# A change to a kernel

A Trainium2 kernel in raw Bass. Each change is traced through the code before it is run; then its result is given, and at the end why.

## The inputs

From the reference program:

~~~python
kernel_name = 'mk_cond_resid_d2_seqx_r2_091e92'
~~~

The reference program's inputs, by name, type and shape:

~~~text
x: float32 [8, 512, 2048]
itok_B_4_50: int32 [8]
itok_B_0_7: int32 [8]
L0_cond_A: float32 [64, 2048, 16]
L0_cond_B: float32 [64, 16, 2048]
L1_cond_W: float32 [2048, 2048]
L1_cond_Wr: float32 [8, 2048]
L1_cond_A: float32 [8, 16, 2048]
L1_cond_B: float32 [8, 2048, 16]
~~~

## The kernel

This version passes the check below. Parts that the changes do not touch are left out, as marked.

~~~python
import concourse.bass as bass
from concourse import mybir
from contextlib import ExitStack
def adapted_moe_lora_kernel(nc, x, adapter_ids, language_ids, A0, B0, W, Wr, A, Bm, out):
    f32, f32r, i32, u32 = mybir.dt.float32, mybir.dt.float32r, mybir.dt.int32, mybir.dt.uint32
    ALU = mybir.AluOpType
    ACT = mybir.ActivationFunctionType
    P = 128
    NB, T, D = x.shape
    NAD, _, R = A0.shape
    E = Wr.shape[0]
    LANG_BIAS, SCALING = 5.0, 2.0
    KT = D // P
    TT = T // P
    ER = E * R
    NAUX = ER + E
    AW = NAUX + R
    ES = E + R
    LOW = 256
    CW = 512
    HT = T // 2
    HK = KT // 2
    HO = D // 2
    KP = HK // 2
    AG = D + NAUX
    assert NB * R == P and ER == P and KT == 16 and TT == 4 and D == 4 * CW
    NI = 7
    LORA = {1: (0, 0), 3: (1, 1), 4: (1, 2), 6: (0, 1)}
    PLAN = []
# ... lines 30 to 37 left out
    SLOTS0, SLOTS = 36, len(PLAN)
    RING, RAWS = 3, 4
    SR = 6
    t_scr = nc.dram_tensor("t_scr", (NI, 2, KP, P, 2, CW), f32, kind="Internal").ap()
    a_scr = nc.dram_tensor("a_scr", (2, P, AG), f32, kind="Internal").ap()
# ... lines 43 to 68 left out
    with ctx:
        def sem(name):
            return ctx.enter_context(nc.semaphore(name))
        def sb(name, shape, dt, c=ctx):
            return c.enter_context(nc.sbuf_tensor(name, shape, dt))
        ident = sb("ident", [P, P], f32)
        iota = sb("iota", [P, E], f32)
        bias = sb("bias", [P, NB, E], f32)
# ... lines 77 to 82 left out
        bt = sb("bt", [P, D], f32, s1)
        late = sb("late", [P, HO], f32, s1)
# ... lines 85 to 107 left out
        pb = ctx.enter_context(nc.psum_tensor("pb", [P, 8, CW], f32))
        ids = sb("ids", [1, NB], i32)
        lid = sb("lid", [P, NB], i32)
        lidf = sb("lidf", [P, NB], f32)
        ioi = sb("ioi", [P, E], i32)
        s2 = ExitStack()
        an = sb("an", [P, D], f32, s2)
        wrn = sb("wrn", [P, D], f32, s2)
        b0n = sb("b0n", [P, D], f32, s2)
        a0t = sb("a0t", [P, D], f32, s2)
        a0h = sb("a0h", [P, KT, P], f32r, s2)
        a0n = sb("a0n", [P, NB, KT, R], f32, s2)
# ... lines 120 to 122 left out
        a0l = sb("a0l", [P, KT, P], f32r, s2)
        a0p = sb("a0p", [P, KT, NB, R], f32, s2)
# ... lines 125 to 137 left out
        bn = ost[:, :, :].rearrange("p t n -> p (t n)").rearrange("p (e j r) -> p e j r", e=E, j=KT)
        bnj = xst[:, :, :, :].rearrange("p a t n -> p (a t n)").rearrange("p (j n) -> p j n", j=KT)
        arh = a0n[:, :, :, :].rearrange("p b j r -> p (b j r)")
        arl = a0p[:, :, :, :].rearrange("p j b r -> p (j b r)")
# ... lines 142 to 148 left out
        def four(b, q, half):
            return quarter(b, q)[:, 4 * half:4 * half + 4, :].rearrange("p k t -> p (k t)")
        c_pool, c_lang, c_ap, c_aph, c_apl, c_bp, c_bph, c_bpl = (
            sem(n) for n in ("c_pool", "c_lang", "c_ap", "c_aph", "c_apl", "c_bp", "c_bph", "c_bpl"))
        c_a0p, c_at, c_ac, c_ah, c_al, c_arh, c_ar = (
            sem(n) for n in ("c_a0p", "c_at", "c_ac", "c_ah", "c_al", "c_arh", "c_ar"))
        c_gm, c_gx, c_gh, c_bnj, c_bt, c_btc = (sem(n) for n in ("c_gm", "c_gx", "c_gh", "c_bnj", "c_bt", "c_btc"))
        d_ids, d_lid, d_a, d_wr, d_b0, d_a0, d_bn = (
            sem(n) for n in ("d_ids", "d_lid", "d_a", "d_wr", "d_b0", "d_a0", "d_bn"))
        d_b0s, d_as, d_gs, d_bt, d_btd, d_ar, d_ag, d_bc = (
            sem(n) for n in ("d_b0s", "d_as", "d_gs", "d_bt", "d_btd", "d_ar", "d_ag", "d_bc"))
        d_x0 = [sem(f"d_x0{n}") for n in range(4)]
        d_x = [sem(f"d_x{n}") for n in range(2)]
        d_raw = [sem(f"d_raw{n}") for n in range(RAWS)]
        d_ts, d_bs = sem("d_ts"), [sem(f"d_bs{n}") for n in range(2)]
        d_ost = [sem(f"d_ost{c}") for c in range(2)]
        d_u2 = [sem(f"d_u2{c}") for c in range(2)]
        d_u3 = [sem(f"d_u3{c}") for c in range(2)]
        c_x0 = [sem(f"c_x0{n}") for n in range(2)]
        c_tr, c_xc, c_xh, c_xl, c_ax = (sem(n) for n in ("c_tr", "c_xc", "c_xh", "c_xl", "c_ax"))
        c_dl, c_x1, c_h0, c_l0, c_add = (sem(n) for n in ("c_dl", "c_x1", "c_h0", "c_l0", "c_add"))
        c_sph, c_spl, c_wh, c_wl, c_used = (sem(n) for n in ("c_sph", "c_spl", "c_wh", "c_wl", "c_used"))
        c_wt, c_wc, c_id, c_t = (sem(n) for n in ("c_wt", "c_wc", "c_id", "c_t"))
        c_sum, c_eva, c_evd = (sem(n) for n in ("c_sum", "c_eva", "c_evd"))
        c_gp, c_ga, c_gd = (sem(n) for n in ("c_gp", "c_ga", "c_gd"))
# ... lines 174 to 181 left out
        def wait_evacuated(e, b, product, c):
# ... lines 183 to 185 left out
            elif product == 0:
# ... lines 187 to 189 left out
        def wait_used(e, g):
# ... lines 191 to 193 left out
            elif b == 0:
# ... lines 195 to 203 left out
        def x_turn(e, n, u):
# ... lines 205 to 208 left out
            if kp == 0:
                b = n - 1
                if q < 2:
                    if n == 2:
                        wait_used(e, SLOTS0 - 1)
# ... lines 214 to 220 left out
        def x_load(e, n, m, parts=range(4)):
            half, cols = m // 4, m % 4
            if n == 0:
                if m >= 4:
                    e.wait_ge(c_tr, 2 * m - 6)
            elif n == 1 and m < 2:
                e.wait_ge(c_bt, 4)
            elif n == 1 or (n == 2 and m < 2):
                if 0 in parts:
                    e.wait_ge(c_tr, 16 * n + 2 * m - 2)
            elif 0 in parts:
                e.wait_ge(c_xc, 16 * (n - 1) + 2 * m - 2)
            if n < 2:
                e.dma_start(x_place(n, m), x_v[n, half, :, :, cols * CW:(cols + 1) * CW])\
                 .then_inc(d_x[m % 2] if n else d_x0[m % 4], 16)
            else:
                for a in parts:
                    for k in range(4):
                        e.dma_start(x_block(m)[32 * a:32 * a + 32, :, k, :], x_b[n, half, cols, k, a])\
                         .then_inc(d_x[m % 2], 16)
# ... lines 241 to 249 left out
        def x_transpose(e, n, u):
# ... lines 251 to 261 left out
            elif u >= 2:
                wait_kept(e, 0, u - 2)
            for k in range(2):
                for t in range(2):
                    at = (u % 2 * 2 + k) * P
                    last = e.transpose(pb[:, x_bank(n, u), (2 * k + t) * P:(2 * k + t + 1) * P],
                                       x_place(n, m)[:, t, at:at + P], ident[:, :])
            last.then_inc(c_tr, 1)
        def x_keep_act(e, u):
            q, kp = x_unit(u)
            e.wait_ge(c_tr, u + 1)
            e.copy(two(0, q, kp), pb[:, x_bank(0, u), :]).then_inc(c_x0[0], 1)
# ... lines 274 to 277 left out
        def x_keep(e, n, u):
# ... lines 279 to 282 left out
            e.copy(two(n, q, kp), pb[:, x_bank(n, u), :]).then_inc(c_xc, 1)
# ... lines 284 to 287 left out
        def x_hi(e, n, u):
# ... lines 289 to 292 left out
            elif u >= 4:
# ... lines 294 to 296 left out
            e.copy(x_high(n, u).rearrange("p k t -> p (k t)"), two(n, q, kp)).then_inc(c_xh, 1)
        def x_lo(e, n, u):
            q, kp = x_unit(u)
            e.wait_ge(c_xh, 16 * n + u + 1)
            e.tensor_tensor(out=x_low(n, u).rearrange("p k t -> p (k t)"), in0=two(n, q, kp),
# ... lines 302 to 315 stand in the diff
            elif u == 8:
                e.wait_ge(c_gd, GD * n + 1)
            e.wait_ge(c_xl, 16 * n + u + 1)
            for k in range(2):
                cols = awb[:, q % 2 * HK + 2 * kp + k, :, :].rearrange("p s n -> p (s n)")
                for t in range(2):
# ... lines 322 to 324 left out
                    last = e.matmul(pb[:, aux_bank(n, u // 8) + t, 0:LOW], x_low(n, u)[:, k, toks], cols[:, 0:LOW],
                                    start=False, stop=u % 8 == 7 and k == 1)
            last.then_inc(c_ax, 1)
        def aux_low(e, n, half):
            e.wait_ge(c_ax, 16 * n + 8 * half + 8)
            if half == 0 and n:
                e.wait_ge(c_gp, GP * n)
            bank = aux_bank(n, half)
            e.copy(auxl[:, 2 * half:2 * half + 2, :], pb[:, bank:bank + 2, AW:2 * AW]).then_inc(c_ga, 1)
        def aux_sum(e, n, half):
            e.wait_ge(c_ga, GA * n + half + 1)
            bank = aux_bank(n, half)
            e.tensor_tensor(out=aux[:, 2 * half:2 * half + 2, :], in0=pb[:, bank:bank + 2, 0:AW],
                            in1=auxl[:, 2 * half:2 * half + 2, :], op=ALU.add).then_inc(c_gd, 1)
        def bx_hi(e, n):
            e.wait_ge(c_gd, GD * n + 2)
            e.copy(st48[:, :, 0:R].bitcast(f32r), aux[:, :, NAUX:AW]).then_inc(c_ga, 1)
            e.copy(st48[:, :, 2 * R:3 * R].bitcast(f32r), aux[:, :, NAUX:AW]).then_inc(c_ga, 1)
# ... lines 343 to 346 left out
        def bx_transpose(e, n):
# ... lines 348 to 351 left out
            for t in range(TT):
                last = e.transpose(pb[:, 6, t * P:(t + 1) * P], st48[:, t, :], ident[:, :])
            last.then_inc(c_gp, 1)
        def bx_keep(e, n):
# ... lines 356 to 358 left out
            e.copy(bxt[:, :], pb[:, 6, :]).then_inc(c_ga, 1)
        def aux_adapted(e, n):
# ... lines 361 to 365 left out
            for t in range(TT):
                last = e.matmul(pb[:, 4 + t // 2, t % 2 * NAUX:(t % 2 + 1) * NAUX], bxt[:, t * P:(t + 1) * P],
                                a0g[:, D:AG], start=True, stop=True)
            last.then_inc(c_gp, 1)
# ... lines 370 to 375 left out
        def top_two(e, n):
            e.wait_ge(c_gd, GD * n + 5)
            e.tensor_tensor(out=lg[:, :, :], in0=aux[:, :, ER:NAUX],
                            in1=bias[:, n:n + 1, :].to_broadcast([P, TT, E]), op=ALU.add).then_inc(c_gd, 1)
# ... lines 380 to 389 left out
        def gate_weights(e, n):
# ... lines 391 to 395 left out
            e.tensor_tensor(out=oh[:, :, :, :], in0=iota[:, :].unsqueeze(1).unsqueeze(1).to_broadcast([P, TT, 2, E]),
                            in1=ixf[:, :, :].unsqueeze(3).to_broadcast([P, TT, 2, E]), op=ALU.is_equal)\
# ... lines 398 to 403 left out
            e.tensor_tensor(out=ohw[:, :, :, :], in0=oh[:, :, :, :],
                            in1=wt2[:, :, :].unsqueeze(3).to_broadcast([P, TT, 2, E]), op=ALU.mult).then_inc(c_gd, 1)
# ... lines 406 to 414 left out
        def hg_transpose(e, n):
            e.wait_ge(c_gd, GD * n + 26)
            e.wait_ge(c_x1, 16 * n + 16)
            for t in range(TT):
                last = e.transpose(pb[:, 6, t * P:(t + 1) * P], hg[:, t, :], ident[:, :])
            last.then_inc(c_gp, 1)
        def hg_hi(e, n):
# ... lines 422 to 426 left out
            e.copy(hgh[:, :], pb[:, 6, :]).then_inc(c_ga, 1)
# ... lines 428 to 437 left out
        def delta(e, n, u):
# ... lines 439 to 454 left out
            for k in range(2):
                at = (q % 2 * HK + 2 * kp + k) * P
                last = e.matmul(pb[:, delta_bank(n, u), k * HT:(k + 1) * HT], a0g[:, at:at + P],
                                bxt[:, q // 2 * HT:(q // 2 + 1) * HT], start=True, stop=True)
            last.then_inc(c_dl, 1)
# ... lines 460 to 464 left out
        def first_hi(e, u):
# ... lines 466 to 471 left out
            if u == 8:
                e.wait_ge(d_ar, 48)
                e.wait_ge(d_as, 32)
            if u == 12:
                e.wait_ge(d_b0s, 32)
            e.copy(xh0[:, 2 * kp:2 * kp + 2, q, :], quarter(0, q)[:, 2 * kp:2 * kp + 2, :]).then_inc(c_h0, 1)
# ... lines 478 to 482 left out
        def add_s1(e, b, half):
            e.wait_ge(c_x1, 16 * b + 16)
            if b == 1:
                wait_used(e, SLOTS0 - 1)
# ... lines 487 to 506 left out
        def sum_hi(e, b, product, kp):
# ... lines 508 to 514 left out
            elif h < SR:
                wait_used(e, SLOTS0 - 1)
# ... lines 517 to 519 left out
            e.copy(sh[:, h % SR, :, :].rearrange("p k t -> p (k t)"), two(b, SUM_QUARTER[product], kp)).then_inc(c_sph, 1)
# ... lines 521 to 537 left out
        def first_load(e, g):
            c, k = divmod(g, 9)
            if g >= 2:
                if (g - 2) % 9 == 8:
                    e.wait_ge(c_wl, g - 1)
                else:
                    e.wait_ge(c_wt, 2 * w_number(g - 2) + 2)
            if g == 8:
                e.wait_ge(d_bt, 16)
            for w in range(2):
                if k == 8:
                    e.dma_start(raw[:, g % 2, 0, w * HT:(w + 1) * HT], bt_scr[:, w, c * HT:(c + 1) * HT])\
                     .then_inc(d_raw[g % 2], 16)
                else:
                    for h in range(2):
                        e.dma_start(w_raw(g)[:, 2 * w:2 * w + 2, h, :], raw_w[c, k, w, :, :, h, :])\
                         .then_inc(d_raw[g % 2], 16)
        def add_identity(e, g):
# ... lines 556 to 559 left out
            for h in range(2):
                block = w_raw(g)[:, 2 * h + k % 2, h, :]
                e.tensor_tensor(out=block, in0=block, in1=ident[:, :], op=ALU.add).then_inc(c_id, 1)
        def w_transpose(e, g, h):
            c, k = divmod(g, 9)
            w = w_number(g)
            if h == 0:
                e.wait_ge(d_raw[g % 2], raw_in(g))
                if k // 2 == c:
                    e.wait_ge(c_id, 4 * c + 2 * (k % 2) + 2)
            if w or h:
                e.wait_ge(c_wc, 2 * w + h)
            else:
                wait_kept(e, 0, 15)
            for j in range(4):
                last = e.transpose(pb[:, 7, j * P:(j + 1) * P], w_raw(g)[:, j, h, :], ident[:, :])
            last.then_inc(c_wt, 1)
        def w_keep(e, g, h):
            w = w_number(g)
            if h == 0 and w >= 2:
                before = g - 2 - (g % 9 < 2)
                e.wait_ge(c_wl, before + 1)
                e.wait_ge(c_t, 4 * w - 4)
                e.wait_ge(d_bs[w % 2], 32 * (w // 2))
            e.wait_ge(c_wt, 2 * w + h + 1)
            e.copy(w_kept(g)[:, h, :], pb[:, 7, :]).then_inc(c_wc, 1)
        def w_sums(e, g):
            w = w_number(g)
            b11, b12 = w_kept(g)[:, 0, 0:HT], w_kept(g)[:, 0, HT:CW]
            b21, b22 = w_kept(g)[:, 1, 0:HT], w_kept(g)[:, 1, HT:CW]
            e.wait_ge(c_wc, 2 * w + 2)
            if w:
                e.wait_ge(d_ts, 16 * w)
            e.tensor_tensor(out=tst[:, 1, :], in0=b22, in1=b12, op=ALU.subtract).then_inc(c_t, 1)
            e.tensor_tensor(out=tst[:, 3, :], in0=b12, in1=b11, op=ALU.subtract).then_inc(c_t, 1)
            e.wait_ge(c_t, 4 * w + 1)
            e.tensor_tensor(out=tst[:, 0, :], in0=tst[:, 1, :], in1=b11, op=ALU.add).then_inc(c_t, 1)
            e.wait_ge(c_t, 4 * w + 3)
            e.tensor_tensor(out=tst[:, 2, :], in0=b21, in1=tst[:, 0, :], op=ALU.subtract).then_inc(c_t, 1)
# ... lines 599 to 601 left out
        def w_store(e, g):
            w = w_number(g)
            e.wait_ge(c_wc, 2 * w + 2)
            e.dma_start(w_place(g, 0, 2), w_kept(g)[:, :, 0:HT]).then_inc(d_bs[w % 2], 16)
            e.dma_start(w_place(g, 6, 1), w_kept(g)[:, 1:2, HT:CW]).then_inc(d_bs[w % 2], 16)
        def w_sums_store(e, g):
            w = w_number(g)
            e.wait_ge(c_t, 4 * w + 4)
            e.dma_start(w_place(g, 2, 4), tst[:, :, :]).then_inc(d_ts, 16)
        def pair_load(e, g):
# ... lines 612 to 621 left out
            elif s == 1:
                e.wait_ge(c_wl, SLOTS0)
            else:
                e.wait_ge(c_wl, SLOTS0 - 4 + s)
# ... lines 626 to 643 left out
        def pair_hi(e, g):
            b, i = place(g)
            if b:
                s = (g - SLOTS0) % RAWS
                e.wait_ge(d_raw[s], raw_before(s) + 16 * ((g - SLOTS0) // RAWS + 1))
            elif i % 9 == 8:
                e.wait_ge(d_raw[g % 2], raw_in(g))
            else:
                e.wait_ge(c_wc, 2 * w_number(g) + 2)
            if g >= RING:
                wait_used(e, g - RING)
            e.copy(pair_split(wh, g), pair_source(g)).then_inc(c_wh, 1)
        def pair_lo(e, g):
            e.wait_ge(c_wh, g + 1)
            e.tensor_tensor(out=pair_split(wl, g), in0=pair_source(g), in1=pair_split(wh, g).bitcast(f32),
                            op=ALU.subtract).then_inc(c_wl, 1)
# ... lines 660 to 663 left out
        def first_products(e, i, h):
# ... lines 665 to 669 left out
            for t in range(TT):
# ... lines 671 to 674 left out
                last = three_products(e, pb[:, t, :], xh0[:, k, q, toks], xl0[:, k, q, toks], i, h,
                                      k == 0 and h == 0, False)
            if h == 1:
                last.then_inc(c_used, 1)
# ... lines 679 to 685 left out
        def first_evacuate(e, c, t):
# ... lines 687 to 689 left out
            if t % 2:
                e.copy(ost[:, t, :], pb[:, t, :]).then_inc(c_eva, 1)
# ... lines 692 to 697 left out
        def products(e, b, i):
# ... lines 699 to 707 left out
            elif first:
                wait_evacuated(e, b - 1, NI - 1, c)
            end = ends_sum(b, i)
            for k in range(2):
                for t in range(2):
                    toks = slice(t * P, (t + 1) * P)
                    last = three_products(e, pb[:, 2 * c + t, :], sh[:, h % SR, k, toks], sl[:, h % SR, k, toks], g, k,
                                          first and k == 0, end and k == 1)
            if end:
                last.then_inc(c_sum, 1)
            else:
                last.then_inc(c_used, 1)
        def gated_products(e, b, i):
            g = pair_of(b, i)
            product = PLAN[i][0]
            half = LORA[product][0]
# ... lines 724 to 726 left out
            for c in range(2):
                if c:
                    wait_evacuated(e, b, product - 1, c)
                for t in range(2):
                    toks = slice((2 * half + t) * P, (2 * half + t + 1) * P)
                    last = three_products(e, pb[:, 2 * c + t, :], hgh[:, toks], hgl[:, toks], g, c,
                                          c == 1, c == 0)
                if c == 0:
                    last.then_inc(c_sum, 1)
            last.then_inc(c_used, 1)
        def acc(c):
            return pb[:, 2 * c:2 * c + 2, :]
        def keep_sum(e, b, c):
# ... lines 740 to 742 left out
            e.copy(u2[:, c, :, :], acc(c)).then_inc(c_eva, 1)
        def add_sum(e, b, product, c):
# ... lines 745 to 750 left out
            elif product == 2:
                e.tensor_tensor(out=u2[:, c, :, :], in0=u2[:, c, :, :], in1=acc(c), op=ALU.add).then_inc(c_evd, 1)
            elif product == 3:
# ... lines 754 to 757 left out
            elif product == 4:
# ... lines 759 to 762 left out
            elif product == 5:
# ... lines 764 to 770 left out
        def store(e, b, product, c):
# ... lines 772 to 774 left out
            elif product == 4:
                e.wait_ge(c_evd, evd_of(b, 4, c))
                e.dma_start(out_v[b, 1, :, :, c * CW:(c + 1) * CW], ost[:, 2 * c:2 * c + 2, :]).then_inc(d_ost[c], 16)
            elif product == 5:
                e.wait_ge(c_evd, evd_of(b, 5, c) + 1)
                e.dma_start(out_v[b, 1, :, :, HO + c * CW:HO + (c + 1) * CW], u3[:, c, :, :]).then_inc(d_u3[c], 16)
            else:
                e.wait_ge(c_evd, evd_of(b, 6, c))
                e.dma_start(out_v[b, 0, :, :, HO + c * CW:HO + (c + 1) * CW], u2[:, c, :, :]).then_inc(d_u2[c], 16)
# ... lines 784 to 786 left out
                SUM_AT[SLOT_OF[(product, None, None) if c == 0 and product in LORA else (product, c, KP - 1)]] = (product, c)
        SPLIT_AT = {}
        for product in range(NI):
# ... lines 790 to 795 stand in the diff
        LOAD_AT = {4 * m - 3 + a: (m, a) for m in range(2, 8) for a in range(4)}
        def adapter_rows(e, n):
            e.wait_ge(c_dl, 16 * n)
            e.wait_ge(c_gp, GP * (n - 1) + 2)
            if n == 1:
                e.wait_ge(d_as, 32)
                e.wait_ge(d_gs, 32)
            for row, part in G_ROWS:
                e.dma_start(a0g[row:row + R, :].bitcast(f32), a_scr[part, n * R:(n + 1) * R, :]).then_inc(d_ag, 16)
        def adapter_columns(e, n):
            e.wait_ge(c_ax, 16 * n)
            if n == 1:
# ... lines 808 to 820 stand in the diff
        def small_transpose(e):
            e.wait_ge(d_wr, 32)
            for k in range(KT):
                last = e.transpose(pb[:, 5, k * ES:(k + 1) * ES], wrn[0:ES, k * P:(k + 1) * P], ident[0:ES, 0:ES])
            last.then_inc(c_ap, 1)
        A_AT = (1, 2, 4, 5)
        def a_hi(e, m):
            e.wait_ge(c_ap, A_AT[m])
            e.copy(awb[:, 4 * m:4 * m + 4, 0, 0:ER], pb[:, m, :].rearrange("p (k n) -> p k n", k=4)).then_inc(c_aph, 1)
        def a_lo(e, m):
            e.wait_ge(c_aph, A_AT[m])
            e.tensor_tensor(out=awb[:, 4 * m:4 * m + 4, 1, 0:ER], in0=pb[:, m, :].rearrange("p (k n) -> p k n", k=4),
                            in1=awb[:, 4 * m:4 * m + 4, 0, 0:ER].bitcast(f32), op=ALU.subtract).then_inc(c_apl, 1)
        def small_hi(e):
            e.wait_ge(c_ap, 3)
            e.copy(awb[:, :, 0, ER:AW], pb[:, 5, 0:KT * ES].rearrange("p (k n) -> p k n", k=KT)).then_inc(c_aph, 1)
        def small_lo(e):
            e.wait_ge(c_aph, 3)
            e.tensor_tensor(out=awb[:, :, 1, ER:AW], in0=pb[:, 5, 0:KT * ES].rearrange("p (k n) -> p k n", k=KT),
                            in1=awb[:, :, 0, ER:AW].bitcast(f32), op=ALU.subtract).then_inc(c_apl, 1)
        def b0_transpose(e, m):
            if m == 0:
                e.wait_ge(d_b0, 16 * NB)
                e.wait_ge(c_apl, 5)
            if m >= 2:
                e.wait_ge(c_bpl, m - 1)
            for k in range(4):
                last = e.transpose(pb[:, 2 + m % 2, k * P:(k + 1) * P], b0n[:, (4 * m + k) * P:(4 * m + k + 1) * P],
                                   ident[:, :])
            last.then_inc(c_bp, 1)
        def b0_hi(e, m):
            e.wait_ge(c_bp, m + 1)
            e.copy(b0h[:, 4 * m:4 * m + 4, :].rearrange("p k n -> p (k n)").bitcast(f32r), pb[:, 2 + m % 2, :])\
             .then_inc(c_bph, 1)
        def b0_lo(e, m):
            e.wait_ge(c_bph, m + 1)
            e.tensor_tensor(out=b0l[:, 4 * m:4 * m + 4, :].rearrange("p k n -> p (k n)").bitcast(f32r),
                            in0=pb[:, 2 + m % 2, :], in1=b0h[:, 4 * m:4 * m + 4, :].rearrange("p k n -> p (k n)"),
                            op=ALU.subtract).then_inc(c_bpl, 1)
        def a0_order(e):
            e.wait_ge(d_a0, 16 * NB)
            e.tensor_copy(a0p[:, :, :, :], a0n[:, :, :, :].rearrange("p b j r -> p j b r")).then_inc(c_a0p, 1)
# ... lines 863 to 869 stand in the diff
                e.wait_ge(c_ac, 4)
            if g >= 6:
                e.wait_ge(c_al, g - 5)
# ... lines 873 to 890 stand in the diff
            cols = slice(half * HO, (half + 1) * HO)
            e.wait_ge(c_ac, 4)
            e.copy(arh[:, cols].bitcast(f32r), a0t[:, cols]).then_inc(c_arh, 1)
        def a0_rows_lo(e, half):
            cols = slice(half * HO, (half + 1) * HO)
            e.wait_ge(c_arh, half + 1)
            e.tensor_tensor(out=arl[:, cols].bitcast(f32r), in0=a0t[:, cols], in1=arh[:, cols], op=ALU.subtract)\
             .then_inc(c_ar, 1)
        def g_products(e, tiles):
            if tiles[0] == 0:
                e.wait_ge(c_al, 4)
                e.wait_ge(c_gd, 1)
            for k in tiles:
                for s, w in enumerate((a0h, a0l)):
                    last = e.matmul(pb[:, 4, 0:2 * AW], w[:, k, :], awb[:, k, :, :].rearrange("p s n -> p (s n)"),
                                    start=k + s == 0, stop=k == KT - 1 and s == 1)
            if tiles[-1] == KT - 1:
                last.then_inc(c_gm, 1)
        def g_low(e):
            e.wait_ge(c_gm, 1)
            e.copy(gxl, pb[:, 4, AW:AW + NAUX]).then_inc(c_gx, 1)
        def g_sum(e):
            e.wait_ge(c_gx, 1)
            e.tensor_tensor(out=gx, in0=pb[:, 4, 0:NAUX], in1=gxl, op=ALU.add).then_inc(c_gx, 1)
        def g_hi(e):
            e.wait_ge(c_gx, 2)
            e.copy(gs[0].bitcast(f32r), gx).then_inc(c_gh, 1)
# ... lines 918 to 920 left out
        def bt_transpose(e, q):
# ... lines 922 to 926 left out
            for j in range(4):
                last = e.transpose(pb[:, 5, j * P:(j + 1) * P], bnj[:, 4 * q + j, :], ident[:, :])
            last.then_inc(c_bt, 1)
        def bt_copy(e, q):
            e.wait_ge(c_bt, q + 1)
            e.copy(bt[:, :].rearrange("c (p j) -> c j p", j=KT)[:, 4 * q:4 * q + 4, :],
                   pb[:, 5, :].rearrange("c (j p) -> c j p", j=4)).then_inc(c_btc, 1)
        def bt_difference(e):
# ... lines 935 to 937 left out
            e.tensor_tensor(out=late[:, :], in0=bt[:, 0:HO], in1=bt[:, HO:D], op=ALU.subtract).then_inc(c_btc, 1)
# ... lines 939 to 944 left out
        def bias_columns(e):
            e.wait_ge(c_pool, 4)
            e.wait_ge(d_lid, 16)
            e.tensor_copy(lidf[:, :], lid[:, :]).then_inc(c_lang, 1)
            e.wait_ge(c_lang, 1)
            e.tensor_tensor(out=bias[:, :, :], in0=iota[:, :].unsqueeze(1).to_broadcast([P, NB, E]),
                            in1=lidf[:, :].unsqueeze(2).to_broadcast([P, NB, E]), op=ALU.is_equal).then_inc(c_lang, 1)
# ... lines 952 to 987 stand in the diff
            for u in range(2):
                x_hi(e, 0, u)
# ... lines 990 to 997 stand in the diff
                if s < 12 and s % 2 == 0:
                    x_keep_act(e, 4 + s)
                if s == 8:
# ... lines 1001 to 1015 stand in the diff
            bx_hi(e, 0)
            w_keep(e, 1, 0)
            bx_keep(e, 0)
# ... lines 1019 to 1030 stand in the diff
                x_lo(e, 0, u)
# ... lines 1032 to 1039 stand in the diff
                if s < 12 and s % 2:
                    x_keep_dve(e, 4 + s)
                if s == 8:
# ... lines 1043 to 1073 stand in the diff
        def pool_start(e):
            e.memset(ident[:, :], 0.0).then_inc(c_pool, 1)
            e.iota(ioi[:, :], pattern=[[1, E]], base=0, channel_multiplier=0).then_inc(c_pool, 1)
            e.wait_ge(c_pool, 2)
            e.affine_select(out=ident[:, :], in_=ident[:, :], compare_op=ALU.not_equal, fill=1.0, base=0,
# ... lines 1079 to 1082 left out
            e.wait_ge(d_a0, 16 * NB)
            e.tensor_copy(a0p[:, :, :, :], a0n[:, :, :, :].rearrange("p b j r -> p j b r")).then_inc(c_a0p, 1)
            e.wait_ge(d_bn, 16)
            for m in range(E):
# ... lines 1087 to 1105 stand in the diff
                 .then_inc(d_a0, 16)
            for m in range(6, 8):
                x_load(e, 0, m)
            for g in range(2):
                first_load(e, g)
            e.wait_ge(c_bpl, 4)
            for s, t in enumerate((b0h, b0l)):
                e.dma_start(b0_scr[:, :, s, :], t[:, :, :]).then_inc(d_b0s, 16)
            e.wait_ge(c_ar, 2)
# ... lines 1115 to 1140 stand in the diff
                    delta(e, 0, 2 * i + 3)
                if i == 7:
                    hg_transpose(e, 0)
# ... lines 1144 to 1150 left out
                    aux_adapted(e, 1)
                if i == 29:
                    delta(e, 1, 0)
# ... lines 1154 to 1169 stand in the diff
                    if u not in (13, 15):
                        delta(e, 0, u)
                if 30 <= i < 35:
# ... lines 1173 to 1184 stand in the diff
                    if i == 2:
                        hg_transpose(e, b)
                    if n < NB:
# ... lines 1188 to 1195 left out
                    if is_lora(b, i):
                        gated_products(e, b, i)
                    else:
# ... lines 1199 to 1208 stand in the diff
                    gate_exp(e, 0)
                if i == 7:
# ... lines 1211 to 1218 stand in the diff
                    first_hi(e, u)
                if 9 <= i < 25:
                    x_hi(e, 1, i - 9)
# ... lines 1222 to 1224 left out
                    bx_keep(e, 1)
                if i == 30:
                    gate_exp(e, 1)
# ... lines 1228 to 1235 stand in the diff
                    for t in (1, 3):
                        first_evacuate(e, i // 9, t)
            for b in range(1, NB):
                n = b + 1
                for i in range(SLOTS):
                    if pair_of(b, i) + 2 < LAST:
                        pair_hi(e, pair_of(b, i) + 2)
                    if i == 2:
                        hg_hi(e, b)
                    if n < NB:
# ... lines 1246 to 1253 left out
                    if i in SPLIT_AT:
# ... lines 1255 to 1257 left out
                        elif n < NB:
                            sum_hi(e, n, 0, kp)
                    if n < NB and i in (21, 37):
                        aux_low(e, n, (i - 21) // 16)
                    if i in SUM_AT and SUM_AT[i][0] == 0:
# ... lines 1263 to 1269 stand in the diff
                for u in DELTAS0.get(i, ()):
                    adapt(e, 0, u)
                for u in DELTAS0.get(i, ()):
                    first_lo(e, u)
                if i == 29:
                    adapt(e, 1, 0)
# ... lines 1276 to 1284 stand in the diff
                if i == 6:
                    gated(e, 0)
                if i == 7:
# ... lines 1288 to 1303 left out
                if i + 4 < SLOTS0:
# ... lines 1305 to 1310 left out
            for b in range(1, NB):
                n = b + 1
                for i in range(SLOTS):
                    if n < NB and i in X_AT:
                        x_turn(e, n, X_AT[i])
                    if pair_of(b, i) + 2 < LAST:
                        pair_lo(e, pair_of(b, i) + 2)
# ... lines 1318 to 1327 left out
                    if n < NB:
# ... lines 1329 to 1342 left out
                    if i in SPLIT_AT:
# ... lines 1344 to 1346 left out
                        elif n < NB:
                            sum_lo(e, n, 0, kp)
                    if n < NB and i in (21, 37):
                        aux_sum(e, n, (i - 21) // 16)
                    if i in SUM_AT and SUM_AT[i][0] >= 1:
# ... lines 1352 to 1372 stand in the diff
                    adapter_columns(e, 2)
                if i == 32:
                    pair_load(e, SLOTS0)
                if i == 33:
                    for g in range(1, 4):
                        pair_load(e, SLOTS0 + g)
# ... lines 1379 to 1383 left out
            for b in range(1, NB):
                n = b + 1
                for i in range(SLOTS):
                    if pair_of(b, i) + 6 < LAST:
                        pair_load(e, pair_of(b, i) + 6)
                    if n < NB:
# ... lines 1390 to 1393 left out
                        if i in LOAD_AT:
                            m, a = LOAD_AT[i]
                            x_load(e, n, m, (a,))
                    if n + 1 < NB and 36 <= i < 44:
                        x_load(e, n + 1, (i - 36) // 4, ((i - 36) % 4,))
                    if i in SUM_AT and SUM_AT[i][0] in (1, 4, 5, 6):
                        store(e, b, *SUM_AT[i])
            for c in range(2):
                e.wait_ge(d_ost[c], 128 + 32 * (NB - 1))
                e.wait_ge(d_u2[c], 16 * (NB - 1))
                e.wait_ge(d_u3[c], 16 * (NB - 1))
        with nc.Block() as block:
            @block.gpsimd
            def _(e):
                pool_start(e)
            @block.sync
# ... lines 1410 to 1412 left out
            @block.scalar
# ... lines 1414 to 1416 left out
            @block.vector
# ... lines 1418 to 1420 left out
            @block.tensor
# ... lines 1422 to 1426 left out
def kernel(**inputs):
# ... lines 1428 to 1437 left out
    for i, (shape, dtype) in enumerate(_OUTS):
# ... lines 1439 to 1443 left out
~~~

## The check

Each version is built for the chip and then run in the instruction-level simulator with its race detector on. The run must end, and the outputs must be finite and agree with the reference within bounds. A version can fail by a data race, a semaphore race, a deadlock, NaN or inf, wrong values, a read of memory that it has not written, or a refusal by the build. The simulator fills memory that was never written with NaN and refuses most reads of bytes that still belong to an earlier tile.

## Change 1, to the kernel above

~~~diff
--- before.py
+++ after.py
@@ -302,14 +302,12 @@
                             in1=x_high(n, u).rearrange("p k t -> p (k t)").bitcast(f32), op=ALU.subtract)\
              .then_inc(c_xl, 1)
         def aux_bank(n, half):
-            return 2 if n == 0 and half else 4
+            return 0 if n == 0 and half else 4
         def aux_products(e, n, u):
             q, kp = x_unit(u)
             if n == 0:
                 if u in (0, 4, 6):
                     e.wait_ge(c_apl, {0: 3, 4: 4, 6: 5}[u])
-                if u == 8:
-                    e.wait_ge(c_bpl, 4)
             elif u == 0:
                 e.wait_ge(c_gd, GD * (n - 1) + 5)
                 e.wait_ge(d_bc, 16 * n)
@@ -790,6 +788,13 @@
             for kp in range(KP):
                 at = UNIT_AT[product] + (1, 3)[kp] if kp < 2 else SLOT_OF[product, 1, kp - 2] + 1
                 SPLIT_AT[at] = (product + 1, kp)
+        W_AT = {0: ((), ((2, 0),), ((2, 1),)), 1: (((3, 0),), ((3, 1),), ()),
+                2: (((4, 0),), ((4, 1),), ((5, 0),)), 3: (((5, 1),), ((6, 0),), ((6, 1),))}
+        for i in range(4, SLOTS0):
+            more = i + 3 < SLOTS0 and (i + 3) % 9 != 8
+            W_AT[i] = (((i + 3, 0),), ((i + 3, 1),), ()) if more else ((), (), ())
+        def next_pair(i):
+            return i + 1 if i < 4 else i + 2
         DELTAS0 = {0: (4, 5), 1: (6, 7), 2: (8, 9), 3: (10, 11), 4: (12,), 5: (13, 14), 6: (15,)}
         X_AT = {4 * (u // 2) + 4 + u % 2: u for u in range(16)}
         AUX_AT = {at + 3: u for at, u in X_AT.items()}
@@ -808,13 +813,13 @@
                 e.wait_ge(d_b0s, 32)
             e.dma_start(awb[:, :, :, NAUX:AW].bitcast(f32), b0_scr[:, :, :, n * R:(n + 1) * R]).then_inc(d_bc, 16)
         G_ROWS = ((0, 0), (R, 0), (2 * R, 1))
-        def warm(e):
+        def warm(e, n):
             e.wait_ge(c_pool, 3)
-            for m in range(18):
+            for m in range(n):
                 e.transpose(pb[:, 4, m % 4 * P:(m % 4 + 1) * P], ident[:, :], ident[:, :])
         def a_transpose(e, m):
-            if m == 0:
-                e.wait_ge(d_a, 16)
+            if m % 2 == 0:
+                e.wait_ge(d_a, 8 * m + 16)
             for k in range(4):
                 last = e.transpose(pb[:, m, k * P:(k + 1) * P], an[:, (4 * m + k) * P:(4 * m + k + 1) * P], ident[:, :])
             last.then_inc(c_ap, 1)
@@ -863,7 +868,8 @@
         def a0_transpose(e, g):
             if g == 0:
                 e.wait_ge(c_a0p, 1)
-                e.wait_ge(c_apl, 2)
+            if g < 2:
+                e.wait_ge(c_bpl, 3 + g)
             if 2 <= g < 6:
                 e.wait_ge(c_ac, g - 1)
             if g == 4:
@@ -873,18 +879,18 @@
             for m in range(4):
                 at = 4 * (g % 4) + m
                 block = a0p[:, at, :, :].rearrange("p b r -> p (b r)") if g < 4 else a0t[:, at * P:(at + 1) * P]
-                last = e.transpose(pb[:, g % 2, m * P:(m + 1) * P], block, ident[:, :])
+                last = e.transpose(pb[:, 2 + g % 2, m * P:(m + 1) * P], block, ident[:, :])
             last.then_inc(c_at, 1)
         def a0_copy(e, g):
             e.wait_ge(c_at, g + 1)
             e.copy(a0t[:, :].rearrange("c (p j) -> c j p", j=KT)[:, 4 * g:4 * g + 4, :],
-                   pb[:, g % 2, :].rearrange("c (j p) -> c j p", j=4)).then_inc(c_ac, 1)
+                   pb[:, 2 + g % 2, :].rearrange("c (j p) -> c j p", j=4)).then_inc(c_ac, 1)
         def a0_hi(e, g):
             e.wait_ge(c_at, 4 + g + 1)
-            e.copy(a0h[:, 4 * g:4 * g + 4, :].rearrange("p k n -> p (k n)"), pb[:, g % 2, :]).then_inc(c_ah, 1)
+            e.copy(a0h[:, 4 * g:4 * g + 4, :].rearrange("p k n -> p (k n)"), pb[:, 2 + g % 2, :]).then_inc(c_ah, 1)
         def a0_lo(e, g):
             e.wait_ge(c_ah, g + 1)
-            e.tensor_tensor(out=a0l[:, 4 * g:4 * g + 4, :].rearrange("p k n -> p (k n)"), in0=pb[:, g % 2, :],
+            e.tensor_tensor(out=a0l[:, 4 * g:4 * g + 4, :].rearrange("p k n -> p (k n)"), in0=pb[:, 2 + g % 2, :],
                             in1=a0h[:, 4 * g:4 * g + 4, :].rearrange("p k n -> p (k n)").bitcast(f32),
                             op=ALU.subtract).then_inc(c_al, 1)
         def a0_rows_hi(e, half):
@@ -952,36 +958,38 @@
             e.wait_ge(c_lang, 2)
             e.tensor_scalar(bias[:, :, :], bias[:, :, :], LANG_BIAS, None, ALU.mult).then_inc(c_lang, 1)
         def pe_start(e):
-            warm(e)
+            warm(e, 18)
             for u in range(2):
                 x_transpose(e, 0, u)
+            warm(e, 4)
             for m in range(2):
                 a_transpose(e, m)
             small_transpose(e)
-            for m in range(2, 4):
-                a_transpose(e, m)
             for u in range(2, 4):
                 x_transpose(e, 0, u)
             for s in range(16):
                 if s < 12:
                     x_transpose(e, 0, 4 + s)
                 aux_products(e, 0, s)
-                if 3 <= s < 7:
-                    b0_transpose(e, s - 3)
-                if 7 <= s < 15:
+                if s < 2:
+                    a_transpose(e, 2 + s)
+                if 5 <= s < 9:
+                    b0_transpose(e, s - 5)
+                if 8 <= s < 12:
+                    a0_transpose(e, s - 8)
+                if 11 <= s < 15:
                     a0_transpose(e, s - 7)
                 if 12 <= s < 15:
                     w_transpose(e, (s - 12) // 2, (s - 12) % 2)
-            g_products(e, range(8))
+            g_products(e, range(7))
             bx_transpose(e, 0)
-            g_products(e, range(8, 12))
+            g_products(e, range(7, 11))
             for u in range(2):
                 delta(e, 0, u)
-            g_products(e, range(12, 16))
-            w_transpose(e, 1, 1)
+            g_products(e, range(11, 16))
             for u in range(2, 4):
                 delta(e, 0, u)
-            w_transpose(e, 2, 0)
+            w_transpose(e, 1, 1)
         def act_start(e):
             x_load(e, 0, 0)
             x_keep_act(e, 0)
@@ -990,8 +998,6 @@
             for m in range(2):
                 a_hi(e, m)
             small_hi(e)
-            for m in range(2, 4):
-                a_hi(e, m)
             x_keep_act(e, 2)
             x_hi(e, 0, 2)
             for s in range(15):
@@ -1001,15 +1007,16 @@
                     aux_low(e, 0, 0)
                 if s < 13:
                     x_hi(e, 0, 3 + s)
-                if 3 <= s < 7:
-                    b0_hi(e, s - 3)
-                if 7 <= s < 11:
-                    a0_copy(e, s - 7)
-                if s in (11, 12):
-                    a0_rows_hi(e, s - 11)
+                if s < 2:
+                    a_hi(e, 2 + s)
+                if 5 <= s < 9:
+                    b0_hi(e, s - 5)
+                if 8 <= s < 12:
+                    a0_copy(e, s - 8)
                 if 11 <= s < 15:
                     a0_hi(e, s - 11)
                 if s in (12, 13):
+                    a0_rows_hi(e, s - 12)
                     w_keep(e, 0, s - 12)
             pair_hi(e, 0)
             aux_low(e, 0, 1)
@@ -1019,12 +1026,11 @@
             for u in range(2):
                 first_hi(e, u)
             g_low(e)
-            w_keep(e, 1, 1)
             for u in range(2, 4):
                 first_hi(e, u)
+            w_keep(e, 1, 1)
             pair_hi(e, 1)
             g_hi(e)
-            w_keep(e, 2, 0)
         def dve_start(e):
             x_keep_dve(e, 1)
             for u in range(2):
@@ -1032,8 +1038,6 @@
             for m in range(2):
                 a_lo(e, m)
             small_lo(e)
-            for m in range(2, 4):
-                a_lo(e, m)
             x_keep_dve(e, 3)
             x_lo(e, 0, 2)
             for s in range(15):
@@ -1043,31 +1047,33 @@
                     aux_sum(e, 0, 0)
                 if s < 13:
                     x_lo(e, 0, 3 + s)
-                if s == 2:
+                if s < 2:
+                    a_lo(e, 2 + s)
+                if 5 <= s < 9:
+                    b0_lo(e, s - 5)
+                if s == 9:
                     bias_columns(e)
-                if 3 <= s < 7:
-                    b0_lo(e, s - 3)
-                if s in (11, 12):
-                    a0_rows_lo(e, s - 11)
                 if 11 <= s < 15:
                     a0_lo(e, s - 11)
+                if s in (12, 13):
+                    a0_rows_lo(e, s - 12)
                 if s in (10, 12):
                     add_identity(e, (s - 10) // 2)
-            pair_lo(e, 0)
+            w_sums(e, 0)
             aux_sum(e, 0, 1)
             bx_lo(e, 0)
-            w_sums(e, 0)
+            pair_lo(e, 0)
             for u in range(2):
                 adapt(e, 0, u)
             for u in range(2):
                 first_lo(e, u)
-            g_sum(e)
             for u in range(2, 4):
                 adapt(e, 0, u)
             for u in range(2, 4):
                 first_lo(e, u)
+            g_sum(e)
+            pair_lo(e, 1)
             g_lo(e)
-            pair_lo(e, 1)
             w_sums(e, 1)
             add_identity(e, 2)
             add_identity(e, 3)
@@ -1087,19 +1093,23 @@
                 e.tensor_copy(bnj[:, :, m * R:(m + 1) * R], bn[:, m, :, :]).then_inc(c_bnj, 1)
         def sp_start(e):
             e.dma_start(ids[:, :], adapter_ids.rearrange("(a n) -> a n", a=1)).then_inc(d_ids, 16)
-            e.dma_start(an[:, :], A.rearrange("e r d -> (e r) d")).then_inc(d_a, 16)
+            e.dma_start(an[:, 0:HO], A.rearrange("e r d -> (e r) d")[:, 0:HO]).then_inc(d_a, 16)
             e.dma_start(wrn[0:E, :], Wr).then_inc(d_wr, 16)
             e.wait_ge(d_ids, 16)
             adapter = [e.value_load(ids[0:1, 0:1], min_val=0, max_val=NAD - 1)]
             e.dma_start(wrn[E:ES, :], B0[bass.ds(adapter[0], 1), :, :].rearrange("a r d -> (a r) d")).then_inc(d_wr, 16)
-            for m in range(1, 5):
+            x_load(e, 0, 1)
+            e.dma_start(an[:, HO:D], A.rearrange("e r d -> (e r) d")[:, HO:D]).then_inc(d_a, 16)
+            for m in range(2, 4):
                 x_load(e, 0, m)
-            e.dma_start(lid[:, :], language_ids.rearrange("(a n) -> a n", a=1).to_broadcast([P, NB])).then_inc(d_lid, 16)
             for b in range(NB):
                 if b:
                     adapter.append(e.value_load(ids[0:1, b:b + 1], min_val=0, max_val=NAD - 1))
                 e.dma_start(b0n[b * R:(b + 1) * R, :], B0[bass.ds(adapter[b], 1), :, :].rearrange("a r d -> (a r) d"))\
                  .then_inc(d_b0, 16)
+                if b == 1:
+                    x_load(e, 0, 4)
+            e.dma_start(lid[:, :], language_ids.rearrange("(a n) -> a n", a=1).to_broadcast([P, NB])).then_inc(d_lid, 16)
             x_load(e, 0, 5)
             for b, a in enumerate(adapter):
                 e.dma_start(a0n[:, b, :, :], A0[bass.ds(a, 1), :, :].rearrange("a (p j) r -> p (a j) r", p=P))\
@@ -1115,26 +1125,23 @@
             e.wait_ge(c_pool, 5)
             for row, part in G_ROWS:
                 e.dma_start(a0g[row:row + R, 0:D].bitcast(f32), (arh, arl)[part][0:R, :]).then_inc(d_ar, 16)
-            for s, t in enumerate((arh, arl)):
-                e.dma_start(a_scr[s, :, 0:D], t).then_inc(d_as, 16)
             first_load(e, 2)
             w_store(e, 0)
             w_sums_store(e, 0)
+            e.dma_start(bn, Bm.rearrange("e (p j) r -> p e j r", p=P)).then_inc(d_bn, 16)
+            e.dma_start(a_scr[0, :, 0:D], arh).then_inc(d_as, 16)
             first_load(e, 3)
             w_store(e, 1)
-            e.dma_start(bn, Bm.rearrange("e (p j) r -> p e j r", p=P)).then_inc(d_bn, 16)
-            first_load(e, 4)
             w_sums_store(e, 1)
+            e.dma_start(a_scr[1, :, 0:D], arl).then_inc(d_as, 16)
             e.wait_ge(c_gh, 2)
             for row, part in G_ROWS:
                 e.dma_start(a0g[row:row + R, D:AG].bitcast(f32), gs[part][0:R, :]).then_inc(d_ag, 16)
             for s in range(2):
                 e.dma_start(a_scr[s, :, D:AG], gs[s]).then_inc(d_gs, 16)
-            w_store(e, 2)
             adapter_columns(e, 1)
         def pe_main(e):
             for i in range(SLOTS0):
-                more = i + 3 < SLOTS0 and (i + 3) % 9 != 8
                 if i == 4:
                     aux_adapted(e, 0)
                 if i in (5, 6):
@@ -1154,16 +1161,12 @@
                 if 30 <= i < 35:
                     for u in range(2):
                         delta(e, 1, 3 * (i - 30) + 1 + u)
-                if i < 2:
-                    w_transpose(e, i + 2, 1)
-                elif more:
-                    w_transpose(e, i + 3, 0)
+                for g, h in W_AT[i][0]:
+                    w_transpose(e, g, h)
                 if i % 9 == 8:
                     first_gated(e, i)
                 else:
                     first_products(e, i, 0)
-                if i < 2:
-                    w_transpose(e, i + 3, 0)
                 if i in (1, 2):
                     bt_transpose(e, 2 * i - 1)
                 for u in DELTAS0.get(i, ()):
@@ -1173,12 +1176,12 @@
                     delta(e, 1, 3 * (i - 30) + 3)
                 if 10 <= i < 26:
                     aux_products(e, 1, i - 10)
-                if i >= 2 and more:
-                    w_transpose(e, i + 3, 1)
+                for g, h in W_AT[i][1]:
+                    w_transpose(e, g, h)
                 if i % 9 != 8:
                     first_products(e, i, 1)
-                if i == 1:
-                    w_transpose(e, 4, 1)
+                for g, h in W_AT[i][2]:
+                    w_transpose(e, g, h)
             for b in range(1, NB):
                 n = b + 1
                 for i in range(SLOTS):
@@ -1199,10 +1202,8 @@
                         products(e, b, i)
         def act_main(e):
             for i in range(SLOTS0):
-                more = i + 3 < SLOTS0 and (i + 3) % 9 != 8
-                if i < 2:
-                    w_keep(e, i + 2, 1)
-                pair_hi(e, i + 2)
+                if i:
+                    pair_hi(e, next_pair(i))
                 if i in (1, 2):
                     bt_copy(e, 2 * i - 2)
                 if i == 5:
@@ -1211,8 +1212,10 @@
                     hg_hi(e, 0)
                 if 9 <= i < 25:
                     x_keep(e, 1, i - 9)
-                if more:
-                    w_keep(e, i + 3, 0)
+                for g, h in W_AT[i][0]:
+                    w_keep(e, g, h)
+                if i == 3:
+                    pair_hi(e, 5)
                 if i in (1, 2):
                     bt_copy(e, 2 * i - 1)
                 for u in DELTAS0.get(i, ()):
@@ -1228,8 +1231,9 @@
                 if i in (31, 32, 33):
                     for kp in ((0, 1), (2,), (3,))[i - 31]:
                         sum_hi(e, 1, 0, kp)
-                if i and more:
-                    w_keep(e, i + 3, 1)
+                for n in (1, 2):
+                    for g, h in W_AT[i][n]:
+                        w_keep(e, g, h)
                 if i in (17, 25):
                     aux_low(e, 1, (i - 17) // 8)
                 if i % 9 == 8:
@@ -1263,7 +1267,8 @@
                         keep_sum(e, b, SUM_AT[i][1])
         def dve_main(e):
             for i in range(SLOTS0):
-                pair_lo(e, i + 2)
+                if i:
+                    pair_lo(e, next_pair(i))
                 if i == 4:
                     aux_final(e, 0)
                     top_two(e, 0)
@@ -1276,9 +1281,11 @@
                 if 30 <= i < 35:
                     for u in range(3 * (i - 30) + 1, 3 * (i - 30) + 4):
                         adapt(e, 1, u)
-                if i + 2 < SLOTS0 and (i + 2) % 9 != 8:
-                    w_sums(e, i + 2)
+                if i and next_pair(i) < SLOTS0 and next_pair(i) % 9 != 8:
+                    w_sums(e, next_pair(i))
                 if i == 3:
+                    pair_lo(e, 5)
+                    w_sums(e, 5)
                     bt_difference(e)
                 if i == 5:
                     gate_weights(e, 0)
@@ -1352,21 +1359,26 @@
                         add_sum(e, b, *SUM_AT[i])
         def sp_main(e):
             for i in range(SLOTS0):
-                if i + 2 < SLOTS0 and (i + 2) % 9 != 8:
-                    w_sums_store(e, i + 2)
+                if i and next_pair(i) < SLOTS0 and next_pair(i) % 9 != 8:
+                    w_sums_store(e, next_pair(i))
+                if i < 5:
+                    first_load(e, i + 4)
+                if 4 <= i < SLOTS0 - 5:
+                    first_load(e, i + 5)
                 if i == 3:
+                    w_store(e, 5)
+                    w_sums_store(e, 5)
                     bt_store(e)
                     bt_difference_store(e)
-                if i + 5 < SLOTS0:
-                    first_load(e, i + 5)
                 if i == 6:
                     adapter_rows(e, 1)
                 if i in (4, 5):
                     x_load(e, 1, i - 4)
                 if i in range(11, 22, 2):
                     x_load(e, 1, (i - 7) // 2)
-                if i + 3 < SLOTS0 and (i + 3) % 9 != 8:
-                    w_store(e, i + 3)
+                for g in {0: (2,), 1: (3,), 2: (4,), 3: (6,)}.get(i, (i + 3,)):
+                    if g < SLOTS0 and g % 9 != 8:
+                        w_store(e, g)
                 if 25 <= i < 33:
                     x_load(e, 2, (i - 25) // 4, ((i - 25) % 4,))
                 if i == 29:
~~~

### Trace

1. The diff in order.
- `aux_bank(0, 1)` moves from banks 2-3 to 0-1, and the `c_bpl >= 4` wait at u == 8 goes.
- `W_AT` and `next_pair` are new tables.
- `warm` takes a count (bank 4). `a_transpose` waits on `d_a` at m = 0 and m = 2.
- `a0_transpose`, `a0_copy`, `a0_hi` and `a0_lo` move from banks 0-1 to 2-3. The `c_apl` wait becomes `c_bpl >= 3 + g`.
- `pe_start`, `act_start` and `dve_start` are reordered.
- `sp_start` splits the `an` load into two DMAs on `d_a` and moves the lid, x, `bn` and `a_scr` transfers.
- `pe_main`, `act_main`, `dve_main` and `sp_main` follow `W_AT` and `next_pair`.

2. Banks 0-1 for the second aux half. Can its first write at u = 8 meet a reader of `a_transpose` 0 or 1? The readers are `a_hi` and `a_lo` 0 and 1. `aux_products(0, 6)` has waited for `c_apl >= 5`, and each `a_lo` follows its `a_hi` through `c_aph`. The a0 work has left these banks, and the removed `c_bpl` wait guarded only banks 2-3. Closed by `{0: 3, 4: 4, 6: 5}[u]`.

3. The `c_ap` and `c_apl` counts. PE issues a0, a1, small, then a2 at s = 0 and a3 at s = 1, so `c_ap` reaches 1, 2, 3, 4, 5, matching `A_AT = (1, 2, 4, 5)`. DVE keeps the same order, so `c_apl` means the same. At u = 0, `c_apl >= 3` also frees bank 5 from `small_lo`. Columns 8-11 are first needed at u = 4, which waits for 4; columns 12-15 wait for 5. The counts agree.

4. Banks 2-3 in turn. `b0_transpose(0)` at s = 5 waits `c_apl >= 5`, after `a_lo` 2 and 3. `b0_transpose` 2 and 3 wait `c_bpl` 1 and 2. `a0_transpose(0)` writes bank 2 after `c_bpl >= 3` (b0 part 2), and `a0_transpose(1)` writes bank 3 after `c_bpl >= 4` (b0 part 3). g = 2 waits `c_ac` 1, g = 3 waits 2, g = 4 waits for all four copies, and g = 6 waits `c_al` 1. No two owners overlap.

5. Could the start deadlock at s = 8? PE runs `b0_transpose(3)`, needing `b0_lo(1)` from DVE s = 6, then `a0_transpose(0)`, needing `b0_lo(2)` from DVE s = 7. ACT s = 8 runs `b0_hi(3)` before `a0_copy(0)`. PE s = 9 needs `b0_lo(3)`, which DVE runs at s = 8. At s = 11 PE does g = 3 then g = 4; the latter needs `a0_copy(3)`, ACT s = 11, issued before `a0_hi(0)`. DVE s = 9 `bias_columns` needs `d_lid`, issued after `x_load(0, 4)`, whose wait is `c_tr >= 2`, met by the first two transposes. No cycle shows.

6. The second warm writes bank 4 before `aux_products(0, 0)` on the same engine. `x_bank` is left out; the `wait_kept(e, 0, 15)` guard on bank 7 suggests that the x pieces lie elsewhere, but that line is not printed.

7. The split load of `an`. Lines: `e.dma_start(an[:, 0:HO], ...).then_inc(d_a, 16)`, later `e.dma_start(an[:, HO:D], ...).then_inc(d_a, 16)`; readers `e.wait_ge(d_a, 8 * m + 16)`, thus 16 for m = 0 and 32 for m = 2. m = 0 and 1 read columns 0-1023, m = 2 and 3 read 1024-2047, so the columns agree with HO = 1024. Is the second DMA held until the first has landed or until PE has passed its wait of 16? Between them SP issues `wrn[0:E]`, waits `d_ids >= 16`, loads a register, issues `wrn[E:ES]` and `x_load(e, 0, 1)`. The last has n = 0 and m = 1, so neither its `c_tr` wait nor any other applies. `d_ids` counts only the ids transfer, which does not tell that `an` has landed. Nothing orders the second DMA after the PE wait.

8. What the value 16 then proves. The Trainium skill's page on DMA says that a transfer's semaphore counts its engines' separate completions, that completion is not FIFO per issuing engine, and that with two DMAs in flight on one semaphore a wait for the first total can pass on a mix of both. Here 12 increments of the first half and 4 of the second already make 16. `a_transpose(e, 0)` would then read columns of `an` still being written. The wait of 32 is sound because it needs both.

9. Do other streams carry an intermediate wait of this kind? `d_wr`, `d_b0`, `d_a0`, `d_as` and `d_gs` are waited for at their full totals. `d_x0` has four semaphores, and its reuse at m >= 4 waits `c_tr >= 2m - 6`, after PE passed the earlier wait. `d_raw[g % 2]` is reused after `c_wt` of g - 2. `d_ts` is held by `wait_ge(d_ts, 16 * w)`, and `d_bs` by parity with `32 * (w // 2)`. Only `d_a` has an intermediate threshold with no return ordering.

10. The W schedule. PE order is (0,0) to (1,1), then 2, 3, 4, (5,0) | (5,1), 6, then one pair per slot from 7. ACT keeps the same order. `w_keep(4, 0)` needs `c_wl >= 3`, `pair_lo(2)` at DVE i = 1. `w_keep(5, 0)` at i = 2 needs `c_wl >= 4`, `pair_lo(3)` at DVE i = 2. `w_keep(6, 0)` at i = 3 needs `c_wl >= 5` and `c_t >= 20`, both from pair 4 at DVE i = 3. `pair_hi(5)` follows (5,1). In a later trip, i = 4, `next_pair` is 6 and W is 7. At the end, i = 33 yields pair 35 and no more W work.

11. The SP side. i = 0..4 load 4..8 and i = 4..30 load 9..35, each once. `first_load(7)` at i = 3 waits `c_wt >= 12`, given by (5,1) at the start of PE i = 3. Stores run 2, 3, 4, then 5 and 6 at i = 3, then 7. Sums stores run 2, 3, 4, 5, 6, with `d_ts` advancing 16 each. Those counts hold.

12. Weighing. Bank moves and the W schedule close on printed waits. The early `d_a` wait is open on every schedule as an ordering matter, even if a timing lets the first half land first. It is among the first waits of PE, so a race detector should report there, as a wait that either DMA's increments can meet; the unsafe read of `an` behind it would be its data-race form. The remaining doubt is whether the detector treats two DMAs of one queue as ordered. The forecast is a semaphore race on `d_a`.

Verdict before the run: it fails with a semaphore race (chance of passing: 20 in 100).

### Result

The version failed with a semaphore race.

~~~text
SemaphoreRace: PE (I-8546) waits for semaphore $123 d_a >= 16, which can be met by SP (I-75) (incremented it to 16) and also by SP (I-93) (incremented it to 32): on hardware the wait may pass after either.
~~~

## Trying a fix

Steps 7 and 8 found this: PE (I-8546) is the m = 0 wait `d_a >= 16`; SP (I-75) and SP (I-93) are the two `an` halves. The halves need separate counts. A second semaphore supplies them without delaying SP behind PE.

~~~diff
--- before.py
+++ after.py
@@ -158,4 +158,5 @@
         d_b0s, d_as, d_gs, d_bt, d_btd, d_ar, d_ag, d_bc = (
             sem(n) for n in ("d_b0s", "d_as", "d_gs", "d_bt", "d_btd", "d_ar", "d_ag", "d_bc"))
+        d_a2 = sem("d_a2")
         d_x0 = [sem(f"d_x0{n}") for n in range(4)]
         d_x = [sem(f"d_x{n}") for n in range(2)]
@@ -820,5 +821,5 @@
         def a_transpose(e, m):
             if m % 2 == 0:
-                e.wait_ge(d_a, 8 * m + 16)
+                e.wait_ge(d_a2 if m else d_a, 16)
             for k in range(4):
                 last = e.transpose(pb[:, m, k * P:(k + 1) * P], an[:, (4 * m + k) * P:(4 * m + k + 1) * P], ident[:, :])
@@ -1100,5 +1101,5 @@
             e.dma_start(wrn[E:ES, :], B0[bass.ds(adapter[0], 1), :, :].rearrange("a r d -> (a r) d")).then_inc(d_wr, 16)
             x_load(e, 0, 1)
-            e.dma_start(an[:, HO:D], A.rearrange("e r d -> (e r) d")[:, HO:D]).then_inc(d_a, 16)
+            e.dma_start(an[:, HO:D], A.rearrange("e r d -> (e r) d")[:, HO:D]).then_inc(d_a2, 16)
             for m in range(2, 4):
                 x_load(e, 0, m)
~~~

Each half of `an` now has its own semaphore, waited for at its full 16: `d_a` before m = 0, `d_a2` before m = 2. PE order covers m = 1 and m = 3. The patch costs one more semaphore, and the message's $123 suggests room below 256. The larger risk is a fault hidden so far, in the moved `bn` load, the exchanged banks or the `W_AT` schedule, some of whose guards stand in left-out lines. The printed counts agree. Chance of passing: 83 in 100.

The patched version passed the check.

The check confirms that separate counts for the two halves of `an` remove the semaphore race and that no hidden fault shows in the moved banks, loads or `W_AT` schedule; the patched version was not run on a chip. The patch cures the fault: it adds no wait, keeps the split load and its early start, and gives up only one more semaphore.

## Why change 1 failed

A wait for a partial total of DMA increments is sound only if each increment it did not count comes after the wait or after the counted ones. The message reports a wait that breaks this rule; the Trainium skill's DMA page gives the ground, separate engine completions. Before the change a single DMA carried `d_a`, so 16 was its full total. A chip could transpose stale columns of `an` (not run).

The trace in hindsight. The forecast was right, and steps 7 and 8 decided it. Step 9 is incomplete on `d_raw`: where `(g - 2) % 9 == 8`, `first_load` waits for `c_wl >= g - 1` and not for `c_wt`. Its closing "Only `d_a`" also takes in streams that it does not name, among them `d_bc`, whose next load waits for `c_ax`, and `d_ag` and `d_x`, whose waits stand in left-out lines. Recounted and sound: `c_tr >= 2` for m = 4, `c_wt >= 12` for `first_load(7)`, `c_wl >= 5` and `c_t >= 20` for `w_keep(6, 0)`. Step 3's first use of columns 8-11 rests on the left-out `x_unit`, and step 6 on the left-out `x_bank`. The result settles step 12's doubt for this wait: the checker does not take the completions of these two DMAs of one queue, on one semaphore, as ordered. As the patched version changes only the semaphores of the `an` load, its pass supports the bank and W schedule findings of steps 2 to 6, 10 and 11 in the simulator.

To carry over. When a wait asks for a partial total of a semaphore, as when one load is split into several DMAs so that a consumer can start early, check that each increment it does not count is ordered after the wait or after the increments that it counts.
